# A change to a kernel

A Trainium2 kernel in raw Bass for eight cores. Each change is traced through the code before it is run; then its result is given, and at the end why.

## The inputs

From the reference program:

~~~python
kernel_name = 'mk_sandwich_d1_jaxref_4096_2bb5d5'
def setup_inputs(seed: int = 0):
    np.random.seed(seed)
    _w = jnp.asarray
    def _L0_attn_setup():
        import jax, jax.numpy as jnp
        import numpy as np
        B, S, HID = (1, 2048, 4096)
        H, HK, D = (32, 8, 128)
        L = D // 4
        key = jax.random.key(seed)
        ks = jax.random.split(key, 7)
        s = 0.02
        return {'hidden_states': jax.random.normal(ks[0], (B, S, HID), jnp.float32), 'Wq': jax.random.normal(ks[1], (H * D, HID), jnp.float32) * s, 'Wk_down': jax.random.normal(ks[2], (HK * L, HID), jnp.float32) * s, 'Wv_down': jax.random.normal(ks[3], (HK * L, HID), jnp.float32) * s, 'Wk_up': jax.random.normal(ks[4], (HK * D, HK * L), jnp.float32) * s, 'Wv_up': jax.random.normal(ks[5], (HK * D, HK * L), jnp.float32) * s, 'Wo': jax.random.normal(ks[6], (HID, H * D), jnp.float32) * s}
    _L0_attn_in = _L0_attn_setup()
    def _L0_ffn_setup():
        import jax, jax.numpy as jnp
        import numpy as np
        R = 16
        NUM_EXPERTS = 8
        TOP_K = 2
        LORA_ALPHA = 32
        SCALING = LORA_ALPHA / R
        key = jax.random.key(seed)
        ks = jax.random.split(key, 6)
        d_in, d_out = (4096, 4096)
        x = jax.random.normal(ks[0], (4, 2048, d_in), dtype=jnp.float32)
        W_base = jax.random.normal(ks[1], (d_out, d_in), dtype=jnp.float32) * 0.02
        b_base = jax.random.normal(ks[2], (d_out,), dtype=jnp.float32) * 0.02
        W_router = jax.random.normal(ks[3], (NUM_EXPERTS, d_in), dtype=jnp.float32) * 0.01
        A = jax.random.normal(ks[4], (NUM_EXPERTS, R, d_in), dtype=jnp.float32) * 0.02
        B = jax.random.normal(ks[5], (NUM_EXPERTS, d_out, R), dtype=jnp.float32) * 0.02
        return {'x': x, 'W_base': W_base, 'b_base': b_base, 'W_router': W_router, 'A': A, 'B': B}
    _L0_ffn_in = _L0_ffn_setup()
    _d = {
        "L0_attn_hidden_states": _L0_attn_in["hidden_states"],
        "L0_attn_Wq": _L0_attn_in["Wq"],
        "L0_attn_Wk_down": _L0_attn_in["Wk_down"],
        "L0_attn_Wv_down": _L0_attn_in["Wv_down"],
        "L0_attn_Wk_up": _L0_attn_in["Wk_up"],
        "L0_attn_Wv_up": _L0_attn_in["Wv_up"],
        "L0_attn_Wo": _L0_attn_in["Wo"],
        "L0_ffn_W_base": _L0_ffn_in["W_base"],
        "L0_ffn_b_base": _L0_ffn_in["b_base"],
        "L0_ffn_W_router": _L0_ffn_in["W_router"],
        "L0_ffn_A": _L0_ffn_in["A"],
        "L0_ffn_B": _L0_ffn_in["B"],
    }
    _x0 = _d["L0_attn_hidden_states"]
    _d["L0_attn_hidden_states"] = jax.random.normal(jax.random.fold_in(jax.random.key(seed), 1), (4, 2048, 4096), dtype=_x0.dtype)
    del _x0
    return _d
~~~

## The kernel

This version passes the check below. Parts that the changes do not touch are left out, as marked.

~~~python
import numpy as np
import ml_dtypes
import concourse.bass as bass
import concourse.mybir as mybir
from concourse.bass_utils import run_bass_kernel_spmd
from contextlib import ExitStack
F32 = mybir.dt.float32
BF16 = mybir.dt.bfloat16
I32 = mybir.dt.int32
AF = mybir.ActivationFunctionType
ALU = mybir.AluOpType
AX = mybir.AxisListType
AP = bass.AP
NPBF = ml_dtypes.bfloat16
D = 4096
S = 2048
HK, H, DH = 8, 32, 128
EPS = 1e-5
ISQ = float(1.0 / np.sqrt(128.0))
NSLOT = 12
KV0, KVS, KVC = 4096, 4112, 37120
class Sem:
    def __init__(self, handle):
        self.h, self.n = handle, 0
class Queue:
    def __init__(self, sem):
        self.sem, self.jobs, self.passed = sem, [], {}
    def _waits(self, tokens):
        need = {}
        for tok in tokens:
            if tok is not None and self.passed.get(tok[0], 0) < tok[1]:
                self.passed[tok[0]] = tok[1]
                need[tok[0]] = tok[1]
        return list(need.items())
    def do(self, fn, *after, tell=True):
        waits = self._waits(after)
        if tell:
            self.sem.n += 1
        self.jobs.append((waits, fn, (self.sem, 1) if tell else None))
        return (self.sem, self.sem.n) if tell else None
    def dma(self, fn, sem, *after):
        waits = self._waits(after)
        sem.n += 16
        self.jobs.append((waits, fn, (sem, 16)))
        return (sem, sem.n)
    def wait(self, *after):
        self.jobs.append((self._waits(after), None, None))
    def emit(self, eng):
        for waits, fn, sig in self.jobs:
            for sem, val in waits:
                eng.wait_ge(sem.h, val)
            if fn is not None:
                ins = fn(eng)
                if sig is not None:
                    ins.then_inc(sig[0].h, sig[1])
# ... lines 56 to 68 left out
class Program:
    def __init__(self):
# ... lines 71 to 73 left out
        ext = lambda n, s, d=F32, k="ExternalInput": nc.dram_tensor(n, s, d, kind=k).ap()
# ... lines 75 to 85 left out
        self.msk_h = ext("cst_mask", [128, 256], BF16)
        self.out_h = ext("out", [1024, D], F32, "ExternalOutput")
        base = 16512
        X, K, W, M = base, base + 65536, base + 139776, base + 188928
# ... lines 90 to 92 left out
        self.AU = at("AU", 32768, BF16, X)
        self.FU = at("FU", 32768, BF16, X)
        self.XT = at("XT", 32768, BF16, K)
        self.WKU = at("WKU", 4096, BF16, K)
# ... lines 97 to 100 left out
        self.WRA = at("WRA", 4352, BF16, K + 65536)
        self.XK = at("XK", 4096, BF16, K + 65536)
        self.RING = at("RING", 2048 * NSLOT, BF16, W)
        self.LAT = at("LAT", 8192, BF16, W + 8 * 4096)
# ... lines 105 to 128 left out
        self.PP = [self.stack.enter_context(nc.psum_tensor(f"ps{i}", [128, 1024], F32)) for i in range(4)]
        sem = lambda n: Sem(self.stack.enter_context(nc.semaphore(n)))
        self.PE, self.ACT, self.DVE, self.POOL, self.SP = (
            Queue(sem(n)) for n in ("s_pe", "s_act", "s_dve", "s_pool", "s_sp"))
        self.ring_sem = [sem(f"s_ring{i}") for i in range(NSLOT)]
# ... lines 134 to 137 left out
        self.xq_sem = [sem(f"s_own{i}") for i in range(8)]
        self.out_sem = [sem(f"s_out{i}") for i in range(7)]
        self.unit = 0
        self.landed = []
        self.free = {b: () for b in range(8)}
    def bk(self, b, off=0, n=512, rows=128):
        return self.PP[b // 2][0:rows, 512 * (b % 2) + off:512 * (b % 2) + off + n]
    def st(self, c, n=1):
        return self.ST[:, c:c + n]
    def next_unit(self, *after):
        n = self.unit
        if n >= 192:
            return
        self.unit += 1
        src = (self.wq_h, self.wo_h, self.wb_h)[n // 64][n % 64]
        slot = n % NSLOT
        self.landed.append(self.POOL.dma(
            lambda e: e.dma_start(out=self.RING[:, 2048 * slot:2048 * (slot + 1)], in_=src),
            self.ring_sem[slot], *after))
    def rsqrt_steps(self, v, y, t, n, *after):
        DVE = self.DVE
        V, Y, T = self.st(v, n), self.st(y, n), self.st(t, n)
        a = DVE.do(lambda e: e.tensor_scalar(out=V, in0=V, scalar1=EPS, scalar2=None, op0=ALU.add), *after)
        a = DVE.do(lambda e: e.tensor_scalar(out=Y.bitcast(I32), in0=V.bitcast(I32), scalar1=-0.5,
                                             scalar2=float(0x5F3759DF), op0=ALU.mult, op1=ALU.add), a)
        for _ in range(2):
            a = DVE.do(lambda e: e.tensor_tensor(out=T, in0=Y, in1=Y, op=ALU.mult), a)
            a = DVE.do(lambda e: e.tensor_tensor(out=T, in0=T, in1=V, op=ALU.mult), a)
            a = DVE.do(lambda e: e.tensor_scalar(out=T, in0=T, scalar1=-0.5, scalar2=1.5, op0=ALU.mult, op1=ALU.add), a)
            a = DVE.do(lambda e: e.tensor_tensor(out=Y, in0=Y, in1=T, op=ALU.mult), a)
        return a
    def consts(self):
        DVE = self.DVE
        self.ones = DVE.do(lambda e: e.memset(self.ONE[:], 1.0))
        self.ones_f = DVE.do(lambda e: e.memset(self.ONF[:], 1.0))
        DVE.do(lambda e: e.memset(self.st(0), EPS))
        self.eps = DVE.do(lambda e: e.memset(self.st(1), 1.0))
        clear = DVE.do(lambda e: e.memset(self.st(8, 4), 0.0))
        for i in range(4):
            self.masks = DVE.do(lambda e, i=i: e.memset(self.ST[32 * i:32 * i + 32, 8 + i:9 + i], 1.0 / 32), clear)
    def phase_a(self):
        PE, ACT, DVE, POOL, SP = self.PE, self.ACT, self.DVE, self.POOL, self.SP
        wkv_tok, x_tok, issued, piece = [], {}, [], {}
        def pace():
            return issued[-8] if len(issued) >= 8 else None
        def load_wkv(q):
            wkv_tok.append(POOL.dma(
                lambda e: e.dma_start(out=self.RING[:, 2048 * q:2048 * (q + 1)], in_=self.wkv_h[q]),
                self.ring_sem[q], pace()))
            issued.append(wkv_tok[-1])
        def x_place(s, q):
            t = self.XO if s < 2 else self.XT
            return t, 16384 * (s % 2) + 2048 * q
        def load_x(s, q):
            t, off = x_place(s, q)
            if (s, q) == (0, 7):
                for i in range(4):
                    piece[i] = POOL.dma(lambda e, i=i: e.dma_start(out=t[:, off + 512 * i:off + 512 * (i + 1)],
                                                                   in_=self.xt_h[7][:, 512 * i:512 * (i + 1)]),
                                        self.piece_sem[i], pace() if i == 0 else None)
                x_tok[s, q] = piece[3]
                issued.append(piece[3])
                return
            x_tok[s, q] = POOL.dma(lambda e: e.dma_start(out=t[:, off:off + 2048], in_=self.xt_h[8 * s + q]),
                                   self.x_sem[8 * s + q], pace())
            issued.append(x_tok[s, q])
# ... lines 204 to 207 left out
        def square(s, q):
            t, off = x_place(s, q)
            n = 8 * s + q
            half = 2048 * (n % 2)
            sq_tok[n] = ACT.do(lambda e: e.activation(out=self.SQ[:, half:half + 2048], in_=t[:, off:off + 2048],
                                                      func=AF.Square), x_tok[s, q], sq_used.get(n - 2),
                                *(piece.values() if n == 7 else ()))
        def kv_unit(s, q):
            t, off = x_place(s, q)
            order = ([(i, fc) for fc in range(4) for i in range(4)] if q == 0
                     else [(i, fc) for i in range(4) for fc in range(4)])
            for n, (i, fc) in enumerate(order):
                tok = PE.do(lambda e, i=i, fc=fc: e.matmul(
                    out=self.bk(fc), lhsT=self.RING[:, 2048 * q + 512 * i + 128 * fc:2048 * q + 512 * i + 128 * fc + 128],
                    rhs=t[:, off + 512 * i:off + 512 * (i + 1)], start=(q == 0 and i == 0), stop=(q == 7 and i == 3)),
                    wkv_tok[q], piece[i] if (s, q) == (0, 7) else x_tok[s, q], *(self.free[fc] if q == 0 and i == 0 else ()), tell=(n == 15))
            kv_tok[s, q] = tok
        def strip(b, i):
            return self.PP[b // 2][32 * i:32 * i + 32, 512 * (b % 2):512 * (b % 2) + 512]
        def sum_unit(s, q):
            t, off = x_place(s, q)
            b = 4 + 2 * (s % 2)
            for i in range(4):
                tok = PE.do(lambda e, i=i: e.matmul(out=strip(b, i), lhsT=self.ONE[:, 0:32],
                                                    rhs=t[:, off + 512 * i:off + 512 * (i + 1)], start=(q == 0), stop=(q == 7)),
                            self.ones, *(self.free[b] if q == 0 else ()), tell=(i == 3 and q == 7))
            return tok
        def sq_unit(s, q):
            b = 5 + 2 * (s % 2)
            n = 8 * s + q
            half = 2048 * (n % 2)
            for i in range(4):
                tok = PE.do(lambda e, i=i: e.matmul(out=strip(b, i), lhsT=self.ONE[:, 0:32],
                                                    rhs=self.SQ[:, half + 512 * i:half + 512 * (i + 1)],
                                                    start=(q == 0), stop=(q == 7)),
                            sq_tok[n], *(self.free[b] if q == 0 else ()), tell=(i == 3))
            sq_used[n] = tok
            return tok
        def colsum(q):
            for fc in range(4):
                for i in range(4):
                    col = 2048 * q + 512 * i + 128 * fc
                    tok = PE.do(lambda e, fc=fc, i=i, col=col: e.matmul(
                        out=self.bk(7, fc, 1), lhsT=self.RING[:, col:col + 128], rhs=self.ONE[:, 0:1],
                        start=(q == 0 and fc == 0 and i == 0), stop=(q == 7 and i == 3), skip_group_check=True),
                        self.ones, tell=(q == 7 and fc == 3 and i == 3))
            if q == 7:
                self.negcs = DVE.do(lambda e: e.tensor_scalar(out=self.st(4, 4), in0=self.bk(7, 0, 4), scalar1=-1.0,
                                                              scalar2=None, op0=ALU.mult), tok)
                self.free[7] = (self.negcs,)
        lat_done = []
        self.centred = self.mean_used = None
        raw, summed, spread = {}, {}, {}
        def hand_over(s, sum_tok, sq_tok_):
            b = 4 + 2 * (s % 2)
            used = spread.get(s - 1)
            def latents(*fcs):
                for fc in fcs:
                    raw[s, fc] = ACT.do(lambda e, fc=fc: e.activation(out=self.TMP[:, 512 * fc:512 * (fc + 1)], in_=self.bk(fc),
                                                                      func=AF.Copy), kv_tok[s, 7], lat_done[-1] if lat_done else None)
                    self.free[fc] = (raw[s, fc],)
            def strips(k, tok):
                summed[s, k] = ACT.do(lambda e: e.activation(out=self.SUM[:, 512 * k:512 * (k + 1)], in_=self.bk(b + k),
                                                             func=AF.Copy), tok, used)
# ... lines 272 to 275 left out
        def spread_sums(s):
            b = 4 + 2 * (s % 2)
            for k in range(2):
                tok = PE.do(lambda e, k=k: e.matmul(out=self.bk(b + k), lhsT=self.ONF[:], rhs=self.SUM[:, 512 * k:512 * (k + 1)],
                                                    start=True, stop=True), summed[s, k], self.ones_f, tell=(k == 1))
            spread[s] = tok
        def group_end(s):
# ... lines 283 to 286 left out
            mean = DVE.do(lambda e: e.tensor_scalar(out=self.MEAN[:], in0=self.bk(b), scalar1=1.0 / (32 * D), scalar2=None,
                                                    op0=ALU.mult), spread[s], busy, self.centred, self.mean_used)
            msq = DVE.do(lambda e: e.tensor_tensor(out=rs, in0=self.MEAN[:], in1=self.MEAN[:], op=ALU.mult), mean)
            var = DVE.do(lambda e: e.scalar_tensor_tensor(out=rs, in0=self.bk(b + 1), scalar=1.0 / (32 * D), in1=rs,
                                                          op0=ALU.mult, op1=ALU.subtract), msq)
            self.free[b], self.free[b + 1] = (mean,), (var,)
            tmp = []
            for fc in range(4):
                tmp.append(DVE.do(lambda e, fc=fc: e.scalar_tensor_tensor(
                    out=self.TMP[:, 512 * fc:512 * (fc + 1)], in0=self.MEAN[:], scalar=self.st(4 + fc),
                    in1=self.TMP[:, 512 * fc:512 * (fc + 1)], op0=ALU.mult, op1=ALU.add), mean, self.negcs, raw[s, fc]))
            self.mean_tok = mean
            return own, rs, mean, var, tmp
        def group_out(s, own, rs, mean, var, tmp):
            std = ACT.do(lambda e: e.activation(out=rs, in_=rs, func=AF.Sqrt, bias=self.st(0)), var, self.eps)
            rstd = DVE.do(lambda e: e.reciprocal(out=rs, in_=rs), std)
            for fc in range(4):
                for hp in range(2):
                    for jp in range(2):
                        rs_t, rs_off = (self.RSTD, 512 * s) if own else (self.RSO, 0)
                        row = 1024 if own else 512
                        lat = DVE.do(lambda e, fc=fc, hp=hp, jp=jp, rs_t=rs_t, rs_off=rs_off, row=row: e.tensor_tensor(
                            out=AP(self.LAT, 64 * jp * 8192 + (2 * fc + hp) * 1024 + 64 * s, [[8192, 64], [256, 4], [1, 64]]),
                            in0=AP(self.TMP, 64 * hp * 2048 + 512 * fc + jp, [[2048, 64], [2, 4], [8, 64]]),
                            in1=AP(rs_t, 64 * hp * row + rs_off + jp, [[row, 64], [2, 4], [8, 64]]),
                            op=ALU.mult), rstd, tmp[fc])
            lat_done.append(lat)
            if own:
# ... lines 315 to 321 left out
        def own_means(s):
            b = 4 + 2 * (s % 2)
            for k in range(4):
                tok = PE.do(lambda e, k=k: e.matmul(out=self.bk(b, k, 1), lhsT=self.MEAN[0:1, 128 * k:128 * (k + 1)],
                                                    rhs=self.ST[0:1, 1:2], start=True, stop=True),
                            self.mean_tok, self.eps, *self.free[b], tell=(k == 3))
            self.mean_used = tok
            DVE.do(lambda e: e.tensor_copy(out=self.st(144 + 4 * s, 4), in_=self.bk(b, 0, 4)), tok)
            neg = DVE.do(lambda e: e.tensor_scalar(out=self.st(64 + 4 * s, 4), in0=self.bk(b, 0, 4), scalar1=-1.0,
                                                   scalar2=None, op0=ALU.mult), tok)
            self.free[b] = (neg,)
        for s in range(4):
# ... lines 334 to 355 left out
            if s == 2:
                SP.dma(lambda e: e.dma_start(out=self.ID[:], in_=self.id_h[:]), self.cst_sem, tok)
                self.cst = SP.dma(lambda e: e.dma_start(out=self.MSK[:], in_=self.msk_h[:]), self.cst_sem)
            if s == 2:
                for k in range(2):
                    self.wku_tok = POOL.dma(lambda e, k=k: e.dma_start(out=self.WKU[:, 2048 * k:2048 * (k + 1)],
                                                                       in_=self.wku_h[k]), self.wku_sem, tok)
        def last_group():
            spread_sums(3)
            group_out(3, *group_end(3))
            ACT.do(lambda e: e.activation(out=self.st(23), in_=self.st(0), func=AF.Exp), self.eps)
            self.lat = lat_done[-1]
        self.last_group = last_group
    def q_mm(self, h, n, banks):
# ... lines 370 to 372 left out
        tok = self.PE.do(lambda e: e.matmul(out=self.bk(banks[half]), lhsT=self.RING[:, col:col + 128],
                                            rhs=self.XO[:, 16384 * half + 512 * ic:16384 * half + 512 * (ic + 1)],
                                            start=(ic == 0), stop=(ic == 31)),
                         self.landed[u], self.centred, *(self.free[banks[half]] if ic == 0 else ()),
                         tell=(ic == 31 or n == 47))
# ... lines 378 to 382 left out
        if ic == 31:
            sl = 1024 * (h % 3) + 512 * half
            ev = self.DVE.do(lambda e: e.tensor_tensor(
                out=self.QT[:, sl:sl + 512], in0=self.bk(banks[half]), in1=self.RSTD[:, 512 * half:512 * (half + 1)],
                op=ALU.mult), tok, self.lat, self.rstd_own, self.q_used.get(h - 3))
            self.free[banks[half]] = (ev,)
            self.q_ev[h, half] = ev
    def sq_place(self, slot):
        return (self.QSQ if slot < 2 else self.QSK)[:, 512 * (slot % 2):512 * (slot % 2) + 512]
    def square(self, slot, src, *after):
        self.sq_tok[slot] = self.ACT.do(lambda e: e.activation(out=self.sq_place(slot), in_=src, func=AF.Square),
                                        self.qsq_used[slot], self.lat, *after)
    def norms(self, n, b):
        PE, DVE = self.PE, self.DVE
        ps, off = self.PP[b // 2], 512 * (b % 2)
        for i in range(n):
            tok = PE.do(lambda e, i=i: e.matmul(out=ps[32 * i:32 * i + 32, off:off + 512], lhsT=self.ONE[:, 0:32],
# ... lines 400 to 405 left out
        self.free[b] = (got,)
        self.diag = DVE.do(lambda e: e.tensor_tensor(out=self.ST[:, 12:14].bitcast(BF16), in0=AP(self.ST, 22, [[208, 128], [0, 4]]),
                                                     in1=self.st(8, 4), op=ALU.mult), got, self.masks, self.diag_used)
    def largest(self, b, q_col, k_col=None):
        PE, DVE = self.PE, self.DVE
        tok = self.diag_used = PE.do(lambda e: e.matmul(out=self.bk(b, 0, 4), lhsT=self.ONE[:], rhs=self.ST[:, 12:14].bitcast(BF16),
                                                        start=True, stop=True), self.diag, *self.free[b])
        got = DVE.do(lambda e: e.reduce_max(out=self.st(q_col), in_=self.bk(b, 0, 2), axis=AX.X), tok, self.bound_done)
        if k_col is not None:
            got = DVE.do(lambda e: e.reduce_max(out=self.st(k_col), in_=self.bk(b, 2, 2), axis=AX.X), tok, self.kmax)
        self.free[b] = (got,)
        return got
    def key_max(self, g, tok):
        self.kmax = self.DVE.do(lambda e: e.tensor_tensor(out=self.st(20 + g % 2), in0=self.st(14), in1=self.st(15), op=ALU.max), tok)
    def bound(self, h, q_col, tok):
        b = 24 + h % 3
        a = self.DVE.do(lambda e: e.tensor_tensor(out=self.st(28), in0=self.st(q_col), in1=self.st(20 + (h // 4) % 2), op=ALU.mult),
                        tok, self.kmax, self.bound_done)
        a = self.DVE.do(lambda e: e.tensor_scalar(out=self.ST[:, 29:30].bitcast(I32), in0=self.ST[:, 28:29].bitcast(I32),
                                                  scalar1=0.5, scalar2=float(0x1FBD1DF5), op0=ALU.mult, op1=ALU.add), a)
        self.bound_tok[h] = self.bound_done = self.DVE.do(lambda e: e.tensor_scalar(
            out=self.st(b), in0=self.st(29), scalar1=-1.05 * ISQ, scalar2=None, op0=ALU.mult), a,
            self.exp_tok.get(20 * (h - 3) + 19))
    def q_src(self, h, half):
        off = 1024 * (h % 3) + 512 * half
        return self.QT[:, off:off + 512]
    def k_src(self, g, r):
        off = KV0 + KVS * g + 512 * r
        return self.KV[:, off:off + 512]
    def up(self):
        PE, ACT, DVE = self.PE, self.ACT, self.DVE
# ... lines 437 to 441 left out
        def evict(dst, b, tok):
            q = (ACT, DVE)[count[0] % 2]
            if q is ACT:
                done = ACT.do(lambda e: e.activation(out=dst, in_=b, func=AF.Copy), tok)
            else:
                done = DVE.do(lambda e: e.tensor_copy(out=dst, in_=b), tok)
            return done
        def key_tile(g, pr):
            b = banks[count[0] % 4]
            for jj in range(2):
                tok = PE.do(lambda e, jj=jj: e.matmul(
                    out=self.bk(b), lhsT=self.WKU[:, 1024 * jj + 128 * g:1024 * jj + 128 * (g + 1)],
                    rhs=AP(self.LAT, 2048 * pr + 256 * jj, [[8192, 128], [1024, 2], [1, 256]]),
                    start=(jj == 0), stop=(jj == 1)), self.lat, self.wku_tok, *self.free[b], tell=(jj == 1))
            self.k_tok[g, pr] = evict(self.k_src(g, pr), self.bk(b), tok)
            self.free[b] = (self.k_tok[g, pr],)
            count[0] += 1
        def value_tile(kc, vh):
# ... lines 460 to 467 left out
            self.v_tok[kc, vh] = evict(AP(self.KV, KV0 + KVS * 4 * vh + 2048 + 129 * kc, [[KVC, 128], [KVS, 4], [1, 128]]),
                                       AP(self.PP[b // 2], 512 * (b % 2), [[1024, 128], [128, 4], [1, 128]]), tok)
            self.free[b] = (self.v_tok[kc, vh],)
            count[0] += 1
# ... lines 472 to 475 left out
        for kc in range(16):
            n, r = kc // 4, kc % 4
            if n < 2 and r < 2:
                self.square(r, self.q_src(n, r), self.q_ev[n, r])
            elif n < 2:
                self.square(r, self.k_src(0, 2 * n + r - 2), self.k_tok[0, 2 * n + r - 2])
            for vh in range(2):
# ... lines 483 to 495 left out
    PVB = (2, 2, 2, 3, 3, 3, 6, 6)
    PVO = (0, 129, 258, 0, 129, 258, 0, 129)
    def phase_b(self):
        PE, ACT, DVE = self.PE, self.ACT, self.DVE
# ... lines 500 to 510 left out
        NU = len(units)
# ... lines 512 to 528 left out
        def soft(J):
# ... lines 530 to 533 left out
            self.exp_tok[J] = ACT.do(lambda e: e.activation(
                out=self.PRB[:, pb:pb + tot], in_=self.bk(J % 2, 0, tot), func=AF.Exp, bias=self.st(24 + h % 3), scale=ISQ),
                s_tok[J], self.bound_tok[h], pv_tok.get(J - 4))
            mask_tok[J] = self.exp_tok[J]
            if pieces[0][5]:
                n, ab = pieces[0][3], pieces[0][1]
                if len(pieces) == 1:
                    mask_tok[J] = DVE.do(lambda e: e.tensor_tensor(
                        out=self.PRB[:, pb:pb + 128], in0=self.PRB[:, pb:pb + 128],
                        in1=self.MSK[:, 128 * ab:128 * (ab + 1)], op=ALU.mult), self.exp_tok[J], self.cst)
                else:
                    mask_tok[J] = DVE.do(lambda e: e.tensor_tensor(
                        out=AP(self.PRB, pb, [[2048, 128], [n, 2], [1, 128]]), in0=AP(self.PRB, pb, [[2048, 128], [n, 2], [1, 128]]),
                        in1=AP(self.MSK, 0, [[256, 128], [128, 2], [1, 128]]), op=ALU.mult), self.exp_tok[J], self.cst)
        def values(J):
            h, u = divmod(J, NU)
# ... lines 550 to 562 left out
        def normalise(h, n, tok):
            b, b0, nb = ((2, 0, 3), (3, 3, 3), (6, 6, 2))[n]
            ps, po = self.PP[b // 2], 512 * (b % 2)
            r = DVE.do(lambda e: e.reciprocal(out=self.st(180 + b0, nb), in_=AP(ps, po + 128, [[1024, 128], [129, nb]])),
                       tok, on_tok.get((h - 1, n)))
            on_tok[h, n] = DVE.do(lambda e: e.tensor_tensor(
                out=AP(self.ON, 128 * b0, [[1024, 128], [128, nb], [1, 128]]),
                in0=AP(ps, po, [[1024, 128], [129, nb], [1, 128]]),
                in1=AP(self.ST, 180 + b0, [[208, 128], [1, nb], [0, 128]]), op=ALU.mult), r, turned.get((h - 1, n)))
            self.free[b] = (on_tok[h, n],)
        def turn(h, n):
            b0, nb = ((0, 3), (3, 3), (6, 2))[n]
            for k in range(nb):
                c = 128 * (b0 + k)
                tok = PE.do(lambda e, k=k, c=c: e.matmul(out=self.bk(7, 128 * k, 128), lhsT=self.ON[:, c:c + 128], rhs=self.ID[:],
                                                         start=True, stop=True),
                            on_tok[h, n], self.cst, *self.free[7], tell=(k == nb - 1))
            turned[h, n] = tok
            c = 1024 * h + 128 * b0
            at_tok[h, n] = DVE.do(lambda e: e.tensor_copy(out=self.AT[:, c:c + 128 * nb], in_=self.bk(7, 0, 128 * nb)), tok)
            self.free[7] = (at_tok[h, n],)
# ... lines 584 to 630 left out
        self.free[0], self.free[1] = (self.exp_tok[32 * NU - 2],), (self.exp_tok[32 * NU - 1],)
    TB = [4, 5, 0, 1, 2, 3, 6, 7]
    def load_xq(self, k, *after):
        t, c = divmod(k, 4)
        dst = self.xq_place(t, c)
        self.xq_tok[k] = self.SP.dma(lambda e: e.dma_start(out=dst, in_=self.xq_h[128 * t:128 * (t + 1), 1024 * c:1024 * (c + 1)]),
                                     self.xq_sem[k % 8], *after)
    def xq_place(self, t, c):
        return (self.STG if t % 2 else self.XQR)[:, 1024 * c:1024 * (c + 1)]
    def dense(self, t, u, og, A, n0, b, *after, tell=False, start, stop):
        n = n0 + 8 * og + u
        off = 2048 * (n % NSLOT)
        def four(e):
            for c in range(4):
                a = 1024 * (4 * u + c) + 128 * t
                ins = e.matmul(out=self.bk(b), lhsT=A[:, a:a + 128], rhs=self.RING[:, off + 512 * c:off + 512 * (c + 1)],
                               start=(start and c == 0), stop=(stop and c == 3))
            return ins
        return self.PE.do(four, self.landed[n], *after, *(self.free[b] if start else ()), tell=tell)
    def early(self, n, at_tok):
        u, t, c = n // 8, n // 4 % 2, n % 4
        a = 1024 * (4 * u + c) + 128 * t
        off = 2048 * ((64 + u) % NSLOT) + 512 * c
        b = self.TB[t]
        self.PE.do(lambda e: e.matmul(out=self.bk(b), lhsT=self.AT[:, a:a + 128], rhs=self.RING[:, off:off + 512],
                                      start=(u == 0 and c == 0), stop=False),
                   self.landed[64 + u], at_tok[4 * u + c, 2], *(self.free[b] if u == 0 and c == 0 else ()), tell=False)
    def phase_c(self):
        PE, ACT, DVE, SP, POOL = self.PE, self.ACT, self.DVE, self.SP, self.POOL
        self.xq_tok = {}
        for k in range(4):
            self.wra_tok = POOL.dma(lambda e, k=k: e.dma_start(out=self.WRA[:, 1088 * k:1088 * (k + 1)],
                                                               in_=self.wra_h[:, 1088 * k:1088 * (k + 1)]),
                                    self.wra_sem, self.pv_end)
        self.load_bt(0, self.pv_end)
        bn = {}
        def evict(t, og, b, tok):
            off = 4096 * t + 512 * og
            ev = ACT.do(lambda e: e.activation(out=self.AU[:, off:off + 512], in_=self.bk(b), func=AF.Copy), tok)
            self.free[b] = (ev,)
            c = 48 * t + 6 * og
            bn[t, og] = DVE.do(lambda e: e.bn_stats(out=self.BN[:, c:c + 6], in_=self.AU[:, off:off + 512]), ev)
        for og in range(7):
            for u in range(8):
                for t in range(2 if og == 0 and u < 7 else 0, 8):
# ... lines 676 to 679 left out
                    if t == 7 and og == 6 and u >= 4:
                        self.load_xq(u - 4, tok)
                    elif t == 7:
                        self.next_unit(tok)
                    if og == 0 and u == 0 and t in (3, 4):
                        self.turn(31, t - 2)
                        if t == 4:
                            for k in range(4, 8):
                                self.load_xq(k, self.turned[31, 2])
        self.sqs_end = None
        self.turned_tok, self.x2_ready, self.added = {}, {}, {}
        squared, cen = {}, {}
        def stats(t):
            a = DVE.do(lambda e: e.bn_aggr(out=self.st(32 + 2 * t, 2), in_=self.BN[:, 48 * t:48 * (t + 1)]), bn[t, 7])
            cen[t] = ACT.do(lambda e: e.activation(out=self.st(80 + t), in_=self.st(33 + 2 * t), func=AF.Sqrt, bias=self.st(0)), a)
        def centre(t):
            r = DVE.do(lambda e: e.reciprocal(out=self.st(48 + t), in_=self.st(80 + t)), cen[t])
            m = DVE.do(lambda e: e.tensor_tensor(out=self.st(56 + t), in0=self.st(32 + 2 * t), in1=self.st(48 + t), op=ALU.mult), r)
            c = DVE.do(lambda e: e.tensor_tensor(out=self.st(72 + t), in0=self.st(64 + t), in1=self.st(56 + t), op=ALU.subtract), m)
            cen[t] = DVE.do(lambda e: e.tensor_scalar(
                out=self.AU[:, 4096 * t:4096 * (t + 1)], in0=self.AU[:, 4096 * t:4096 * (t + 1)], scalar1=self.st(48 + t),
                scalar2=self.st(72 + t), op0=ALU.mult, op1=ALU.add), c, bn[t, 7])
        def add(t, k):
            off, n = 4096 * t + 1024 * k, 4 * t + k
            x = self.added[t, k] = DVE.do(lambda e: e.tensor_tensor(
                out=self.AU[:, off:off + 1024], in0=self.AU[:, off:off + 1024], in1=self.xq_place(t, k), op=ALU.add),
                cen[t], self.xq_tok[n])
            if t < 6:
                self.load_xq(n + 8, x)
            elif t == 6:
                self.next_unit(x)
        def squares(t, *ks):
            for k in ks:
                off, n = 4096 * t + 1024 * k, 4 * t + k
                squared[t] = self.sqs_end = ACT.do(lambda e, off=off, n=n: e.activation(
                    out=self.SQS[:], in_=self.AU[:, off:off + 1024], func=AF.Square, accum_out=self.st(112 + n)),
                    self.added[t, k], self.pv_end, self.sqs_end)
        def rstd(t0):
            a = DVE.do(lambda e: e.reduce_sum(out=self.st(152 + t0, 4), in_=AP(self.ST, 112 + 4 * t0, [[208, 128], [4, 4], [1, 4]]),
                                              axis=AX.X), squared[t0 + 3])
            a = DVE.do(lambda e: e.tensor_scalar(out=self.st(152 + t0, 4), in0=self.st(152 + t0, 4), scalar1=1.0 / D,
                                                 scalar2=None, op0=ALU.mult), a)
            self.r2_tok[t0] = self.rsqrt_steps(152 + t0, 160 + t0, 168 + t0, 4, a)
        def turn(t, f, pair):
            b = 2 * pair
            def eight(e):
                for k in range(8):
                    off = 4096 * t + 128 * (8 * f + k)
                    ins = e.matmul(out=self.PP[pair][:, 128 * k:128 * (k + 1)], lhsT=self.AU[:, off:off + 128], rhs=self.ID[:],
                                   start=True, stop=True)
                return ins
            tok = PE.do(eight, self.added[t, f], *self.free[b], *self.free[b + 1])
            dst = AP(self.X3T, 8192 * f + 128 * t, [[32768, 128], [1024, 8], [1, 128]])
            src = AP(self.PP[pair], 0, [[1024, 128], [128, 8], [1, 128]])
            if t == 7:
                got = DVE.do(lambda e: e.tensor_copy(out=dst, in_=src), tok)
            else:
                got = ACT.do(lambda e: e.activation(out=dst, in_=src, func=AF.Copy), tok)
            self.free[b] = self.free[b + 1] = (got,)
            self.turned_tok[t, f] = got
        self.turn2, self.squares = turn, squares
        owed = []
        for t in range(8):
            for u in range(8):
                tok = self.dense(t, u, 7, self.AT, 64, 4 + t % 4, start=(u == 0), stop=(u == 7), tell=(u == 7 or t == 7))
                if t == 7:
                    owed.append(tok)
                if t >= 1:
                    if u == 0:
                        stats(t - 1)
                        if t >= 2:
                            add(t - 2, 3)
                        centre(t - 1)
                    elif u in (1, 2, 3):
                        add(t - 1, u - 1)
                if t >= 2 and u % 2 == 1:
                    turn(t - 2, u // 2, u // 2 % 2)
                if t >= 3 and u in (3, 5):
                    squares(t - 3, u // 2 - 1)
            evict(t, 7, 4 + t % 4, tok)
        stats(7)
        add(6, 3)
        centre(7)
        for k in range(4):
            add(7, k)
        for tok in owed:
            self.next_unit(tok)
        self.rstd = rstd
    def load_bt(self, og, *after):
        b = 1024 * (og % 2)
        sem = self.bt_sem[og % 2]
        self.POOL.dma(lambda e: e.dma_start(out=self.BT[:, b:b + 512], in_=self.bt_h[:, 512 * og:512 * (og + 1)]), sem, *after)
        self.bt_tok[og] = self.POOL.dma(lambda e: e.dma_start(out=self.BT[:, b + 512:b + 1024],
                                                              in_=AP(self.bb_h.tensor, 512 * og, [[0, 128], [1, 512]])), sem, *after)
    TD = [4, 5, 6, 7, 0, 1, 2, 3]
    def phase_d(self):
        PE, ACT, DVE, SP, POOL = self.PE, self.ACT, self.DVE, self.SP, self.POOL
        routed, hw_ready, hwt = {}, {}, {}
        bn, loraed = {}, {}
        place = lambda t, b0: (b0 + t % 4 // 2, 136 * (t % 2))
        def router(t, b0):
            b, off = place(t, b0)
            def mms(e):
                for ic in range(32):
                    ins = e.matmul(out=self.bk(b, off, 136), lhsT=self.X3T[:, 1024 * ic + 128 * t:1024 * ic + 128 * (t + 1)],
                                   rhs=self.WRA[:, 136 * ic:136 * (ic + 1)], start=(ic == 0), stop=(ic == 31))
                return ins
            routed[t] = self.router_end = PE.do(mms, *(self.turned_tok[t, f] for f in range(4)), self.wra_tok, *self.free[b])
        def experts(t0, b0):
            L = 32 * t0
            lg, mx, ex, cw = (AP(self.SML, L + 32 * k, [[256, 128], [8, 4], [1, 8]]) for k in range(4))
            top = lambda n: AP(self.SML, L + 32 + n, [[256, 128], [8, 4], [0, 8]])
            for t in range(t0, t0 + 4):
                b, off = place(t, b0)
                a = DVE.do(lambda e, t=t, b=b, off=off: e.tensor_scalar(
                    out=self.SML[:, L + 8 * (t - t0):L + 8 * (t - t0) + 8], in0=self.bk(b, off, 8), scalar1=self.st(160 + t),
                    scalar2=None, op0=ALU.mult), routed[t0 + 3], self.r2_tok[t0], self.added[7, 3])
            for t in range(t0, t0 + 4):
                m = DVE.do(lambda e, t=t: e.max(out=self.SML[:, L + 32 + 8 * (t - t0):L + 40 + 8 * (t - t0)],
                                                in_=self.SML[:, L + 8 * (t - t0):L + 8 * (t - t0) + 8]), a)
            d = DVE.do(lambda e: e.tensor_tensor(out=ex, in0=lg, in1=top(0), op=ALU.subtract), m)
            x = ACT.do(lambda e: e.activation(out=ex, in_=ex, func=AF.Exp), d)
            g = DVE.do(lambda e: e.tensor_tensor(out=cw, in0=lg, in1=top(1), op=ALU.is_ge), m)
            c = DVE.do(lambda e: e.tensor_tensor(out=cw, in0=cw, in1=ex, op=ALU.mult), g, x)
            a = DVE.do(lambda e: e.reduce_sum(out=self.st(176 + t0, 4), in_=cw, axis=AX.X), c)
            a = DVE.do(lambda e: e.reciprocal(out=self.st(184 + t0, 4), in_=self.st(176 + t0, 4)), a)
            a = DVE.do(lambda e: e.scalar_tensor_tensor(out=cw, in0=cw, scalar=2.0, in1=AP(self.ST, 184 + t0, [[208, 128], [1, 4], [0, 8]]),
                                                        op0=ALU.mult, op1=ALU.mult), a)
            for t in range(t0, t0 + 4):
                b, off = place(t, b0)
                hw_ready[t] = DVE.do(lambda e, t=t, b=b, off=off: e.tensor_tensor(
                    out=AP(self.HWR, 128 * (t % 4), [[512, 128], [16, 8], [1, 16]]),
                    in0=AP(self.PP[b // 2], 512 * (b % 2) + off + 8, [[1024, 128], [16, 8], [1, 16]]),
                    in1=AP(self.SML, L + 96 + 8 * (t - t0), [[256, 128], [1, 8], [0, 16]]), op=ALU.mult), a, hwt.get(0))
            self.free[b0] = self.free[b0 + 1] = (hw_ready[t0 + 3],)
        def hw_turn(t0, b):
            for t in range(t0, t0 + 4):
                tok = PE.do(lambda e, t=t: e.matmul(out=self.bk(b, 128 * (t - t0), 128), lhsT=self.HWR[:, 128 * (t % 4):128 * (t % 4 + 1)],
                                                    rhs=self.ID[:], start=True, stop=True), hw_ready[t0 + 3], *self.free[b])
            hwt[t0] = ACT.do(lambda e: e.activation(out=self.HWT[:, 128 * t0:128 * (t0 + 4)], in_=self.bk(b), func=AF.Copy), tok)
            self.free[b] = (hwt[t0],)
        def lora_evict(t, og, b=None):
            b = self.TD[t] if b is None else b
            bt = 1024 * (og % 2)
            tok = PE.do(lambda e: e.matmul(out=self.bk(b), lhsT=self.HWT[:, 128 * t:128 * (t + 1)],
                                           rhs=self.BT[:, bt:bt + 512], start=False, stop=True), hwt[4 * (t // 4)], self.bt_tok[og])
            off, c = 4096 * t + 512 * og, 48 * t + 6 * og
            ev = DVE.do(lambda e: e.scalar_tensor_tensor(
                out=self.FU[:, off:off + 512], in0=self.bk(b), scalar=self.st(160 + t), in1=self.BT[:, bt + 512:bt + 1024],
                op0=ALU.mult, op1=ALU.add), tok, self.bt_tok[og], self.r2_tok[4 * (t // 4)], self.kept if (t, og) == (7, 0) else None)
            self.free[b] = (ev,)
            bn[t, og] = DVE.do(lambda e: e.bn_stats(out=self.BN[:, c:c + 6], in_=self.FU[:, off:off + 512]), ev)
            loraed[og] = ev
        def block(t, u, og, tell=False):
            return self.dense(t, u, og, self.X3T, 128, self.TD[t], *(self.turned_tok[t, f] for f in range(4)),
                              start=(u == 0), stop=False, tell=tell)
        for t in range(4):
            router(t, 2)
            self.turn2(6, t, 0)
        fills = {3: (7, 0), 6: (7, 1), 9: (7, 2), 12: (7, 3)}
        for n in range(32):
            block(n % 4, n // 4, 0)
            if n in fills:
                self.turn2(fills[n][0], fills[n][1], 0)
            if n in (0, 2, 4, 6):
                self.squares(n // 2, 2, 3)
            if n == 8:
                self.squares(4, 2, 3)
            if n in (13, 18):
                self.squares(5 + (n == 18), 0, 1, 2, 3)
            if n == 12:
                self.rstd(0)
            if n == 24:
                experts(0, 2)
        hw_turn(0, 2)
        self.squares(7, 0, 1, 2, 3)
        self.load_bt(1, self.sqs_end)
        for u in range(8):
            for t in range(4, 8):
                tok = block(t, u, 0, tell=(t == 7))
            self.next_unit(tok)
            if u == 0:
                for t in range(4):
                    lora_evict(t, 0)
                self.rstd(4)
            if u == 2:
                for t in range(4, 8):
                    router(t, 4)
                experts(4, 4)
                self.kept = DVE.do(lambda e: e.tensor_copy(out=self.XK[:], in_=self.AU[:, 4096 * 7:4096 * 8]),
                                   self.router_end, *(self.added[7, k] for k in range(4)))
            if u == 6:
                hw_turn(4, 4)
        for t in range(4, 8):
            lora_evict(t, 0)
        self.load_bt(2, loraed[0])
        add_tok = {}
        for og in range(1, 7):
            for u in range(8):
                for t in range(8):
                    tok = block(t, u, og, tell=(t == 7))
                    if u == 7:
                        lora_evict(t, og)
                self.next_unit(tok)
            if og + 2 < 8:
                self.load_bt(og + 2, loraed[og])
        spare = tok
        out_tok = {}
        y_tok = {}
        def stage(n):
            k = n % 7
            return self.STG[:, 1024 * k:1024 * (k + 1)] if k < 3 else self.OUT[:, 1024 * (k - 3):1024 * (k - 2)]
        def stats(t):
            a = DVE.do(lambda e: e.bn_aggr(out=self.st(32 + 2 * t, 2), in_=self.BN[:, 48 * t:48 * (t + 1)]), bn[t, 7])
            return ACT.do(lambda e: e.activation(out=self.st(80 + t), in_=self.st(33 + 2 * t), func=AF.Sqrt, bias=self.st(0)), a)
        def shift(t, std):
            r = DVE.do(lambda e: e.reciprocal(out=self.st(48 + t), in_=self.st(80 + t)), std)
            m = DVE.do(lambda e: e.tensor_tensor(out=self.st(56 + t), in0=self.st(32 + 2 * t), in1=self.st(48 + t), op=ALU.mult), r)
            c = DVE.do(lambda e: e.tensor_tensor(out=self.st(72 + t), in0=self.st(144 + t), in1=self.st(56 + t), op=ALU.subtract), m)
            if t == 7:
                for k in (1, 2, 3):
                    off = 4096 * t + 1024 * k
                    y_tok[t, k] = ACT.do(lambda e, off=off: e.activation(
                        out=self.FU[:, off:off + 1024], in_=self.FU[:, off:off + 1024], func=AF.Identity,
                        bias=self.st(72 + t), scale=self.st(48 + t)), c, bn[t, 7])
                off = 4096 * t
                y_tok[t, 0] = DVE.do(lambda e: e.tensor_scalar(
                    out=self.FU[:, off:off + 1024], in0=self.FU[:, off:off + 1024], scalar1=self.st(48 + t),
                    scalar2=self.st(72 + t), op0=ALU.mult, op1=ALU.add), c, bn[t, 7])
                return
            for hf in range(2):
                off = 4096 * t + 2048 * hf
                y_tok[t, 2 * hf] = y_tok[t, 2 * hf + 1] = ACT.do(lambda e, off=off: e.activation(
                    out=self.FU[:, off:off + 2048], in_=self.FU[:, off:off + 2048], func=AF.Identity,
                    bias=self.st(72 + t), scale=self.st(48 + t)), c, bn[t, 7])
        PAIRS = (0, 1, 3)
        def back(t, k):
            pair = PAIRS[(4 * t + k) % 3]
            b = 2 * pair
            def eight(e):
                for j in range(8):
                    c = 1024 * (8 * k + j) + 128 * t
                    ins = e.matmul(out=self.PP[pair][:, 128 * j:128 * (j + 1)], lhsT=self.X3T[:, c:c + 128], rhs=self.ID[:],
                                   start=True, stop=True)
                return ins
            return pair, PE.do(eight, *self.free[b], *self.free[b + 1])
        def add(t, k):
            n = 4 * t + k
            off, to = 4096 * t + 1024 * k, stage(n)
            if t == 7:
                add_tok[t, k] = DVE.do(lambda e: e.tensor_tensor(
                    out=to, in0=self.FU[:, off:off + 1024], in1=self.XK[:, 1024 * k:1024 * (k + 1)], op=ALU.add),
                    y_tok[t, k], self.kept, out_tok.get(n - 7), spare)
            else:
                pair, tok = back(t, k)
                add_tok[t, k] = DVE.do(lambda e: e.tensor_tensor(
                    out=to, in0=self.FU[:, off:off + 1024], in1=self.PP[pair][:], op=ALU.add),
                    y_tok[t, k], tok, out_tok.get(n - 7), spare)
                self.free[2 * pair] = self.free[2 * pair + 1] = (add_tok[t, k],)
            out_tok[n] = SP.dma(lambda e: e.dma_start(out=self.out_h[128 * t:128 * (t + 1), 1024 * k:1024 * (k + 1)], in_=to),
                                self.out_sem[n % 7], add_tok[t, k])
        for t in range(8):
            b = 4 + t % 2
            for u in range(8):
                self.dense(t, u, 7, self.X3T, 128, b, start=(u == 0), stop=False)
                if u == 1 and t >= 2:
                    add(t - 2, 2)
                if u == 1 and t >= 1:
                    shift(t - 1, std)
                if u == 2 and t >= 2:
                    add(t - 2, 3)
                if t == 7 and u >= 4:
                    add(6, u - 4)
                elif t >= 1 and u in (4, 6):
                    add(t - 1, u // 2 - 2)
            lora_evict(t, 7, b)
            std = stats(t)
        shift(7, std)
        for k in range(4):
            add(7, k)
        SP.wait(*(out_tok[n] for n in range(25, 32)))
    def build(self):
        self.bt_tok, self.r2_tok = {}, {}
        self.consts()
        self.phase_a()
        self.phase_b()
        self.phase_c()
        self.phase_d()
        with self.nc.Block() as block:
            block.tensor(self.PE.emit)
            block.scalar(self.ACT.emit)
            block.vector(self.DVE.emit)
            block.gpsimd(self.POOL.emit)
            block.sync(self.SP.emit)
        self.stack.close()
        return self.nc
def own_tokens(p):
    return np.concatenate([np.arange(128) + 128 * (2 * i + p) for i in range(8)])
def lay_weights(inputs):
    f32 = np.float32
    c = np.ascontiguousarray
    get = lambda n: np.asarray(inputs[n], f32)
    g = {}
    wk = get("L0_attn_Wk_down").reshape(8, 32, D)
    wv = get("L0_attn_Wv_down").reshape(8, 32, D)
    wkv = np.concatenate([wk, wv], axis=1).reshape(512, D)
    g["wkv"] = c(wkv.T.reshape(8, 4, 128, 512).transpose(0, 2, 1, 3)).reshape(8, 128, 2048)
    ku = get("L0_attn_Wk_up").T.reshape(2, 128, 1024).transpose(1, 0, 2).reshape(128, 2048)
    vu = get("L0_attn_Wv_up").T.reshape(2, 128, 1024).transpose(1, 0, 2).reshape(128, 2048)
    g["wkuv"] = c(np.stack([ku, vu]))
    wq = get("L0_attn_Wq").reshape(32, 128, 2, 16, 128)
    g["wq"] = c(wq.transpose(0, 2, 4, 3, 1)).reshape(64, 128, 2048)
    for name, key in (("wo", "L0_attn_Wo"), ("wb", "L0_ffn_W_base")):
        wo = get(key).reshape(8, 512, 8, 4, 128)
        g[name] = c(wo.transpose(0, 2, 4, 3, 1)).reshape(64, 128, 2048)
    ra = np.concatenate([get("L0_ffn_W_router"), get("L0_ffn_A").reshape(128, D)], axis=0)
    g["wra"] = c(ra.reshape(136, 32, 128).transpose(2, 1, 0)).reshape(128, 32 * 136)
    g["bt"] = c(get("L0_ffn_B").transpose(0, 2, 1).reshape(128, D))
    g["bb"] = c(get("L0_ffn_b_base"))
    g["cst_ident"] = np.eye(128, dtype=NPBF)
    return g
def make_mask(p):
    c = np.arange(128)
    q = 128 * p + np.arange(128)
    out = []
    for par in (p, 1 - p):
        row = 32 * (c // 16) + 16 * par + c % 16
        out.append((row[:, None] <= q[None, :]).astype(NPBF))
    return np.concatenate(out, axis=1)
def make_in_maps(inputs):
    x = np.asarray(inputs["L0_attn_hidden_states"], np.float32)
    g = lay_weights(inputs)
    maps = []
    for core in range(8):
        b, p = core // 2, core % 2
        m = dict(g)
        own, other = own_tokens(p), own_tokens(1 - p)
        xs = x[b][np.concatenate([own, other])]
        m["xt"] = np.ascontiguousarray(
            xs.reshape(4, 512, 8, 4, 128).transpose(0, 2, 4, 3, 1)).reshape(32, 128, 2048)
        m["xq"] = np.ascontiguousarray(xs[:1024])
        m["cst_mask"] = make_mask(p)
        maps.append(m)
    return maps
def kernel(**inputs):
    in_maps = make_in_maps(inputs)
    nc = Program().build()
    res = run_bass_kernel_spmd(nc, in_maps, core_ids=list(range(8)))
    out = np.empty((4, S, D), np.float32)
    for core in range(8):
        b, p = core // 2, core % 2
        out[b, own_tokens(p)] = res.results[core]["out"]
    return out
~~~

## The check

Each version is built for the chip and then run in the instruction-level simulator with its race detector on. The run must end, and the outputs must be finite and agree with the reference within bounds. A version can fail by a data race, a semaphore race, a deadlock, NaN or inf, wrong values, a read of memory that it has not written, or a refusal by the build. The simulator fills memory that was never written with NaN and refuses most reads of bytes that still belong to an earlier tile. The race detector takes semaphore waits and drains, with what follows from them, as order. Queue order serves between TensorE's matmuls and transposes, except in the row-tile case below; on another engine it does not order a compute instruction's write after an earlier compute instruction's read, whatever the distance. It also counts as data races, when nothing orders them, two engines on one PSUM bank and 32-partition quadrant, reads included; two matmuls from different row tiles of one tiling mode into one bank and quadrant; and two Pool instructions in which different Q7 cores both read or both write the same 16 partitions, the cores being counted from each operand's start partition. A wait on an engine's compute instruction covers its earlier compute instructions. Most reads of SBUF or PSUM bytes last written under another tensor's name are refused, padding included.

## Change 1, to the kernel above

~~~diff
--- before.py
+++ after.py
@@ -834,8 +834,8 @@
             return self.dense(t, u, og, self.X3T, 128, self.TD[t], *(self.turned_tok[t, f] for f in range(4)),
                               start=(u == 0), stop=False, tell=tell)
         for t in range(4):
+            self.turn2(6, t, 0)
             router(t, 2)
-            self.turn2(6, t, 0)
         fills = {3: (7, 0), 6: (7, 1), 9: (7, 2), 12: (7, 3)}
         for n in range(32):
             block(n % 4, n // 4, 0)
@@ -897,15 +897,17 @@
             m = DVE.do(lambda e: e.tensor_tensor(out=self.st(56 + t), in0=self.st(32 + 2 * t), in1=self.st(48 + t), op=ALU.mult), r)
             c = DVE.do(lambda e: e.tensor_tensor(out=self.st(72 + t), in0=self.st(144 + t), in1=self.st(56 + t), op=ALU.subtract), m)
             if t == 7:
-                for k in (1, 2, 3):
+                for k in (2, 3):
                     off = 4096 * t + 1024 * k
                     y_tok[t, k] = ACT.do(lambda e, off=off: e.activation(
                         out=self.FU[:, off:off + 1024], in_=self.FU[:, off:off + 1024], func=AF.Identity,
                         bias=self.st(72 + t), scale=self.st(48 + t)), c, bn[t, 7])
-                off = 4096 * t
-                y_tok[t, 0] = DVE.do(lambda e: e.tensor_scalar(
-                    out=self.FU[:, off:off + 1024], in0=self.FU[:, off:off + 1024], scalar1=self.st(48 + t),
-                    scalar2=self.st(72 + t), op0=ALU.mult, op1=ALU.add), c, bn[t, 7])
+                for k in (0, 1):
+                    off = 4096 * t + 1024 * k
+                    y_tok[t, k] = DVE.do(lambda e, off=off: e.tensor_scalar(
+                        out=self.FU[:, off:off + 1024], in0=self.FU[:, off:off + 1024], scalar1=self.st(48 + t),
+                        scalar2=self.st(72 + t), op0=ALU.mult, op1=ALU.add), c, bn[t, 7])
+                    add(t, k)
                 return
             for hf in range(2):
                 off = 4096 * t + 2048 * hf
@@ -927,15 +929,20 @@
             n = 4 * t + k
             off, to = 4096 * t + 1024 * k, stage(n)
             if t == 7:
-                add_tok[t, k] = DVE.do(lambda e: e.tensor_tensor(
-                    out=to, in0=self.FU[:, off:off + 1024], in1=self.XK[:, 1024 * k:1024 * (k + 1)], op=ALU.add),
-                    y_tok[t, k], self.kept, out_tok.get(n - 7), spare)
-            else:
-                pair, tok = back(t, k)
-                add_tok[t, k] = DVE.do(lambda e: e.tensor_tensor(
-                    out=to, in0=self.FU[:, off:off + 1024], in1=self.PP[pair][:], op=ALU.add),
-                    y_tok[t, k], tok, out_tok.get(n - 7), spare)
-                self.free[2 * pair] = self.free[2 * pair + 1] = (add_tok[t, k],)
+                for m in ((0, 512), (512, 1024)) if k == 3 else ((0, 1024),):
+                    add_tok[t, k] = DVE.do(lambda e, m=m: e.tensor_tensor(
+                        out=to[:, m[0]:m[1]], in0=self.FU[:, off + m[0]:off + m[1]],
+                        in1=self.XK[:, 1024 * k + m[0]:1024 * k + m[1]], op=ALU.add),
+                        y_tok[t, k], self.kept, out_tok.get(n - 7), spare)
+                    out_tok[n] = SP.dma(lambda e, m=m: e.dma_start(
+                        out=self.out_h[128 * t:128 * (t + 1), 1024 * k + m[0]:1024 * k + m[1]], in_=to[:, m[0]:m[1]]),
+                        self.out_sem[n % 7], add_tok[t, k])
+                return
+            pair, tok = back(t, k)
+            add_tok[t, k] = DVE.do(lambda e: e.tensor_tensor(
+                out=to, in0=self.FU[:, off:off + 1024], in1=self.PP[pair][:], op=ALU.add),
+                y_tok[t, k], tok, out_tok.get(n - 7), spare)
+            self.free[2 * pair] = self.free[2 * pair + 1] = (add_tok[t, k],)
             out_tok[n] = SP.dma(lambda e: e.dma_start(out=self.out_h[128 * t:128 * (t + 1), 1024 * k:1024 * (k + 1)], in_=to),
                                 self.out_sem[n % 7], add_tok[t, k])
         for t in range(8):
@@ -948,14 +955,15 @@
                     shift(t - 1, std)
                 if u == 2 and t >= 2:
                     add(t - 2, 3)
-                if t == 7 and u >= 4:
-                    add(6, u - 4)
-                elif t >= 1 and u in (4, 6):
+                if t == 7 and u >= 5:
+                    add(6, u - 5)
+                elif 1 <= t < 7 and u in (4, 6):
                     add(t - 1, u // 2 - 2)
             lora_evict(t, 7, b)
             std = stats(t)
+        add(6, 3)
         shift(7, std)
-        for k in range(4):
+        for k in (2, 3):
             add(7, k)
         SP.wait(*(out_tok[n] for n in range(25, 32)))
     def build(self):
~~~

### Trace

1. The diff, hunk by hunk.
 - Hunk A (phase_d start): `self.turn2(6, t, 0)` now precedes `router(t, 2)`. It touches banks 0/1 (turn), banks 2/3 (router), X3T, AU and WRA.
 - Hunk B (`shift`, t == 7): the ACT pieces become k = 2, 3. The DVE pieces become k = 0, 1, each followed by a call `add(t, k)`. It touches FU, ST columns 55 and 79, and the stage buffers.
 - Hunk C (`add`, t == 7): the add and its DMA move into a loop over column ranges, two halves for k == 3. It touches STG/OUT, XK and out_sem[n % 7].
 - Hunk D (final loop): add(6, 0..2) go to u = 5, 6, 7 of t == 7, and add(6, 3) goes after the loop. The closing loop keeps only k = 2, 3.

2. Hunk A, PSUM. `turn(6, t, 0)` writes PP[0] after `self.added[t, f], *self.free[b], *self.free[b + 1]`. On trip 0, free[0] and free[1] hold the ACT copy of turn(5, 2), since u // 2 % 2 = 0 there. On trip 1 they hold the ACT copy of turn(6, 0), and on trip 3 that of turn(6, 2). Router 0 writes bank 2 at offset 0, router 1 bank 2 at 136, and routers 2 and 3 bank 3. Those banks wait on free[2] or free[3], which hold the copy of turn(5, 3). No bank is shared between the two kinds of work, so their order does not matter for PSUM.

3. Hunk A, data. Could router(t) depend on something that turn2(6, t) now overtakes? The router reads X3T columns 1024*ic + 128*t for t = 0..3, and turn 6 writes columns with 128*6. The two are disjoint. The router keeps its waits on turned_tok[t, f] for f = 0..3 and on wra_tok. Turn 6 reads AU at 4096*6 + 1024*f, written by added[6, f], on which it waits. Those bytes become FU only from lora_evict(6, 0) on, much later, whose DVE write waits for a later PE token.

4. Hunk A, possible cycle. PE waits for added[6, 0], a DVE token. Its chain is cen[6], then `stats(6)` on ACT, then bn[6, 7], all queued in phase_c before any phase_d work. It also needs xq_tok[24], loaded after added[4, 0]. None of these needs router 0. The ACT copy of turn(6, 0) waits only for that turn. The Queue class recomputes `passed` from the new order, so no wait is lost by a stale record. XK overlies WRA, but its write waits for `self.router_end`, which at that point is router(7).

5. Hunk B, names. `shift` calls `add`, which is defined later in the same function. The t == 7 branch first runs at `shift(7, std)`, after `def add`. Before that, shift runs only for t = 0..6 and returns through the other path. The name resolves to the phase_d `add`, not the phase_c one.

6. Hunk B, same-engine order. Does the DVE read-after-write have a wait? The Trainium skill's VectorE page says that the pipeline drain does not make a same-engine read-after-write safe. Here `tensor_scalar` on FU piece 0 waits for c, and the add waits for `y_tok[t, k]`, the token just made. For k = 1 the same holds. Piece 1 at 28672 + 1024 is in no ACT instruction now, because ACT covers 30720 onward. The lambda binds `off=off`. The in-place update reads data written by lora_evict for og 2 and 3, and bn[7, 7] is waited on, a later DVE token that covers the earlier ones. The operand forms equal those of the old k = 0 piece, all in SBUF with a whole row range.

7. Hunk C, stage slots. n = 28 gives k = 0, STG 0:1024, with predecessor 21. n = 29 gives STG 1024:2048, predecessor 22. n = 30 gives STG 2048:3072, predecessor 23. n = 31 gives OUT 0:1024, predecessor 24, which is add(6, 0). Each `out_tok.get(n - 7)` exists by then: 21, 22 and 23 come from t = 5, and 24 comes at t = 7, u = 5. DVE waits for the full earlier transfer before it overwrites a slot.

8. Hunk C, halves of n = 31. Range (0, 512) writes to[:, 0:512] from FU 31744:32256 and XK 3072:3584. Range (512, 1024) takes the adjacent halves. `m=m` is bound in both lambdas. Slicing an access pattern again is already used in `self.xt_h[7][:, 512 * i:...]`, and both halves lie inside the slot. DRAM columns are 3072:3584 and 3584:4096, disjoint. XK was written by `self.kept`, under its own name, and the add waits for it.

9. Hunk C, semaphore. out_sem[3] gets n = 3, 10, 17, 24, then two increments of 16 for n = 31: values 16, 32, 48, 64, 80, 96. The DMA page warns that two transfers in flight on one semaphore make an intermediate wait unsafe. Who waits at 80? `out_tok[n]` is overwritten by the second half, so the token becomes 96, and 80 is never waited on. The wait at 64 is on DVE before the first half's add. The SP DMA waits for that add, so neither 16 can meet the wait for 64. The wait in `SP.wait(*(out_tok[n] for n in range(25, 32)))` is for the total, and covers both transfers.

10. For n = 28..30 the single range (0, 1024) issues one DMA each. The early `return` avoids the old trailing DMA, so nothing is sent twice. For t < 7 the body is dedented unchanged, with its free updates and its DMA.

11. Hunk D, enumeration. For t = 1..6, u = 4 and 6 give add(t - 1, 0) and add(t - 1, 1). The next t gives add(t - 2, 2) at u = 1 and add(t - 2, 3) at u = 2. At t = 7 that completes add(5, 2) and add(5, 3). Then u = 5, 6, 7 give add(6, 0), add(6, 1), add(6, 2), and add(6, 3) follows the loop. The four t = 7 adds come as two in shift and two in the last loop. All 32 occur once and n stays ascending, so every predecessor lookup is met.

12. Hunk D, banks. Row 6 uses PAIRS[(24 + k) % 3]: pairs 0, 1, 3, 0. The t = 7 accumulation is in bank 5, which belongs to pair 2. back(6, 3) therefore opens a group in banks 0 and 1, after `self.free[0]` = add_tok[6, 0]. It reads X3T, which nothing writes at this stage. It does not disturb the open or just finished group in bank 5.

13. Hunk D, deadlock. DVE order is now: evict of bank 5, bn_stats, bn_aggr of t = 7, add(6, 3), then shift 7. The evict waits for PE's lora matmul, which precedes back(6, 3) on PE. back(6, 3) waits for add(6, 0), which is earlier on DVE. add(6, 3) waits for y_tok[6, 3] on ACT, queued at t = 7, u = 1, and for out_tok[20]. ACT's Sqrt for t = 7 waits for bn_aggr, earlier on DVE than add(6, 3). Every edge points backwards. Could the later SP order block? DMA n = 27 precedes 28, as its add precedes on DVE.

14. Final ACT pieces. y_tok[7, 2] and y_tok[7, 3] wait for c and bn[7, 7]. DVE adds of k = 2, 3 wait for those ACT tokens. While ACT works on FU 30720 onward, the DVE pieces k = 0, 1 and their adds touch FU 28672:30720 only, so the two do not meet.

15. Weighing. The addresses of X3T, STG and OUT are in left-out `__init__` lines. The diff keeps which rows and slots are used, and keeps `spare` on every output add. No printed line yields a race, a missed wait or a wrong index. The riskiest new access is the split n = 31 store sharing out_sem[3], closed by `out_tok[n]` holding only the later total and by `out_tok.get(n - 7)` ahead of both adds. The forecast is that the version passes.

Verdict before the run: it passes the check (chance of passing: 95 in 100).

### Result

The version passed the check.

## Why change 1 passed

A near version failed with a data race:

~~~text
RaceCondition: Single-core race (core 0)
WRITE(OUT_65) without proper synchronization with prior op READ(OUT_65) that updates s_out3 to 64, but this WRITE only waited on s_out3 >= 48. The prior op is SDMA packets on HWDGE queue of SP (qSPDynamicHW) engines 0,1,2,3,4,5,6,7,8,9,10,11,12,13,14,15 (#58 on engine 0).
Prior Instruction I-18753 :  SP DMACopy out=[dt.float32@out_set+3145728:[[4096, 128], [1, 1024]]] in=[dt.float32@OUT_65_set:[[4096, 128], [1, 1024]]] queue=qSPDynamicHW mode=Copy oob_is_err=True cce_op=AluOpType.bypass single_packet=False ant_dge_precooked=True  update:S[s_out3]+=16
[cut]
~~~

From that version to this one:

~~~diff
--- before.py
+++ after.py
@@ -958,5 +958,5 @@
                 if t == 7 and u >= 5:
                     add(6, u - 5)
-                elif t >= 1 and u in (4, 6):
+                elif 1 <= t < 7 and u in (4, 6):
                     add(t - 1, u // 2 - 2)
             lora_evict(t, 7, b)
~~~

The weakest place is the schedule of row 6 at t == 7. Against earlier stores, a stage slot is guarded only by `out_tok.get(n - 7)`, the store seven before, so `add` may be called only once for each n. At t == 7 the first branch sends `add(6, u - 5)` at u = 5, 6, 7. The line `elif 1 <= t < 7 and u in (4, 6):` keeps u = 4 from sending anything more, and `add(6, 3)` follows the loop.

The near version had `elif t >= 1`. At t = 7, u = 4 it called `add(6, 0)`, and u = 5 called it again. Both have n = 24, stage slot 3 (`OUT` 0:1024) and `out_sem[3]`. Stores n = 3, 10, 17 bring that semaphore to 48, and the first n = 24 store to 64. The second add waits only for n = 17, value 48, and may overwrite `OUT` while the first store still reads it. The message says this: "updates s_out3 to 64" against "only waited on s_out3 >= 48", with the store at offset 3145728 = 768 * 4096, row 128 * 6, column 0.

The deciding rule comes from the code and the message. The DMA page agrees that only the full increment of a transfer shows it is done.

On a chip. No chip run of this version is shown, and a pass in the simulator leaves that open.

The trace in hindsight. Step 11 decided it: it listed row 6 as u = 5, 6, 7 plus one after the loop, and found that "All 32 occur once and n stays ascending". Step 7 supplies the slot predecessors, 24 among them for n = 31. Step 15 named the split n = 31 store as riskiest, while the near version shows the t = 7 branch to be the sensitive one; step 11 had closed that too. The pass settles, for the checker, the shared semaphore of step 9 and the reordered turns of steps 2 to 4. The buffer addresses rest on partly left-out `__init__` lines, as step 15 says.

To carry over. When calls that reuse a ring of staging slots are moved between loop branches, list every call for the last trip and confirm that each index is issued once, since a wait on n - 7 does not cover a repeat of n.
